# A change to a kernel

A Trainium2 kernel in raw Bass. Each change is traced through the code before it is run; then its result is given, and at the end why.

## The inputs

From the reference program:

~~~python
kernel_name = 'mk_prb_d2_jaxref_r8_2e6dd8'
~~~

The reference program's inputs, by name, type and shape:

~~~text
L0_attn_hidden_states: float32 [4, 512, 128]
L0_attn_wq: float32 [128, 1024]
L0_attn_wk: float32 [128, 1024]
L0_attn_wv: float32 [128, 1024]
L0_attn_wo: float32 [1024, 128]
L0_attn_W1: float32 [16, 64, 64]
L0_attn_b1: float32 [16, 1, 64]
L0_attn_theta: float32 [16, 64, 1]
L0_attn_theta_bias: float32 [16, 1, 1]
L0_attn_alpha: float32 [64]
L0_attn_gamma: float32 [16, 1, 64]
L0_attn_beta: float32 [16, 1, 64]
L0_ffn_Wg: float32 [128, 16]
L0_ffn_bg: float32 [16]
L0_ffn_w1: float32 [16, 128, 128]
L0_ffn_b1: float32 [16, 1]
L0_ffn_w2: float32 [16, 128, 128]
L0_ffn_b2: float32 [16, 1]
L0_ffn_w3: float32 [16, 128, 128]
L0_ffn_b3: float32 [16, 1]
L1_attn_Wq: float32 [128, 128]
L1_attn_Wk: float32 [128, 128]
L1_attn_Wv: float32 [128, 128]
L1_attn_Wo: float32 [128, 128]
L1_attn_bo: float32 [128]
L1_ffn_Wg: float32 [4, 128, 4]
L1_ffn_bg: float32 [4, 4]
L1_ffn_W1: float32 [4, 128, 512]
L1_ffn_b1: float32 [4, 512]
L1_ffn_W2: float32 [4, 512, 128]
L1_ffn_b2: float32 [4, 128]
~~~

## The kernel

This version passes the check below. Parts that the changes do not touch are left out, as marked.

~~~python
from contextlib import ExitStack
import concourse.bass as bass
from concourse import mybir
F32 = mybir.dt.float32
F32R = mybir.dt.float32r
ALU = mybir.AluOpType
ACT = mybir.ActivationFunctionType
AX_X = mybir.AxisListType.X
P = 128
B, S = 4, 512
NT = S // P
H, HD = 16, 64
NP = H // 2
K = 64
NC = S // K
D = H * HD
W = NP * HD
E0, TOP0 = 16, 32
AH, AD = 16, 8
QH = 4
NQ = AH // QH
E1, F1, R1 = 4, 512, 4
NF = F1 // P
CONST = {}
def constants(np):
    cols, at = [], 0
    def put(name, a):
        nonlocal at
        full = np.zeros((P, a.shape[1]), np.float32)
        full[:a.shape[0]] = a
        cols.append(full)
        CONST[name] = (at, a.shape[0], a.shape[1])
        at += a.shape[1]
    part = np.arange(P)
    put("ident", np.eye(P))
    half = (part[None, :] // K == np.arange(2)[:, None]).astype(np.float32)
    put("half", half)
    put("half_t", half.T)
    mean = np.zeros((P, NP, H))
    spread = np.zeros((H, NP, P))
    for p in range(NP):
        for hh in range(2):
            mean[hh * HD:(hh + 1) * HD, p, 2 * p + hh] = 1.0 / HD
            spread[2 * p + hh, p, hh * HD:(hh + 1) * HD] = 1.0
    put("mean", mean.reshape(P, NP * H))
    put("spread", spread.reshape(H, NP * P))
    put("token_rate", (1.0 / (part % K + 1))[:, None])
    put("slots", np.tile(np.arange(1, TOP0 + 1)[None], (P, 1)))
    low = (np.arange(E1)[None, :] < np.arange(E1)[:, None]).astype(np.float32)
    put("lower", np.tile(low.reshape(1, -1), (P, 1)))
    row = part % 32
    put("q_minus", -(((row >= 8) & (row < 16)) | (row == 25)).astype(np.float32)[:, None])
    put("k_minus", (-((row >= 16) & (row < 24)).astype(np.float32)
                    + ((row == 24) | (row == 25)))[:, None])
    put("k_ones", ((row == 24) | (row == 25)).astype(np.float32)[:, None])
    put("ln_eps", np.full((P, 1), 1e-5))
    put("ttt_eps", np.full((P, 1), 1e-6))
    return np.concatenate(cols, 1).astype(np.float32)
def build(nc, A, out, const_d, dbg=None):
    with ExitStack() as ctx:
        def sb(name, shape, dt=F32):
            return ctx.enter_context(nc.sbuf_tensor(name, shape, dt))
        def sem(name):
            return ctx.enter_context(nc.semaphore(name))
        bank = [ctx.enter_context(nc.psum_tensor(f"bank{n}", [P, 512], F32)) for n in range(8)]
        cst = sb("cst", [P, const_d.shape[1]])
        x1 = sb("x1", [P, B * NT, P])
        xsq = x1
        W2 = sb("W2", [P, E1, NF, P])
        w4 = sb("w4", [P, 4, P])
        b1r = sb("b1r", [E1 * NF, P])
        b2r = sb("b2r", [E1, P])
        boB = sb("boB", [P, P])
        Wg1 = sb("Wg1", [P, R1, E1])
        bgB = sb("bgB", [P, R1, E1])
        first_layer = ExitStack()
        def sb(name, shape, dt=F32):
            return first_layer.enter_context(nc.sbuf_tensor(name, shape, dt))
        PIECE = B * W
        arena = sb("arena", [P, 10 * PIECE])
        def piece(k, n=PIECE, off=0):
            return arena[:, k * PIECE + off:k * PIECE + off + n]
        def C(name):
            at, rows, width = CONST[name]
            return cst[0:rows, at:at + width]
# ... lines 86 to 121 left out
        XK = piece(2).rearrange("p (b a c) -> p b a c", b=B, a=NP)
        U = piece(3).rearrange("p (b w) -> p b w", b=B)
# ... lines 124 to 133 left out
        BE = B * E0
# ... lines 135 to 146 left out
        OH = piece(0, 2 * PIECE).rearrange("p (q t k) -> p q t k", q=2, t=NT)
        WP = piece(2).rearrange("p (t k) -> p t k", t=NT)
        WPT = piece(3, 4 * PIECE).rearrange("p (b g s) -> p b g s", b=B, g=E0 // 4)
# ... lines 150 to 152 left out
        o3 = piece(1).rearrange("p (g b d) -> p g b d", g=E0 // 4, b=B)
        first_layer.close()
        def sb(name, shape, dt=F32):
            return ctx.enter_context(nc.sbuf_tensor(name, shape, dt))
        QW = QH * 32
        W1r = sb("W1r", [P, E1, F1])
        W1h = sb("W1h", [P, E1, F1], F32R)
        W1l = sb("W1l", [P, E1, F1], F32R)
        wr = sb("wr", [P, 2, NQ, QW])
        wrh = sb("wrh", [P, 2, NQ, QW], F32R)
        wrl = sb("wrl", [P, 2, NQ, QW], F32R)
        wT4 = sb("wT4", [P, 4, P])
        b1c = sb("b1c", [P, E1 * NF])
        xn2 = sb("xn2", [P, B * NT, P])
        st2 = sb("st2", [P, 4, B * NT])
        xn2T = sb("xn2T", [P, B * S])
        cur = sb("cur", [P, NT, P])
        curT = sb("curT", [P, S])
        xH = sb("xH", [P, S], F32R)
        xL = sb("xL", [P, S], F32R)
        cH = sb("cH", [P, S], F32R)
        cL = sb("cL", [P, S], F32R)
        hi = sb("hi", [P, 2, S], F32R)
        kx = sb("kx", [P, 2, S], F32R)
        qx = sb("qx", [P, S], F32R)
        qm = sb("qm", [P, S], F32R)
        Mt = sb("Mt", [P, NT, QW])
        Vx = sb("Vx", [P, NT, AH, 32])
        ex = sb("ex", [P, 4, S])
        hb = sb("hb", [P, 4, S])
        ob = sb("ob", [P, S])
        den = sb("den", [P, 2, NT, QH])
        an = sb("an", [P, NT, P])
        aT = sb("aT", [P, S])
        lg = sb("lg", [P, NT, E1])
        lgx = sb("lgx", [P, 3, NT, E1 * E1])
        gt = sb("gt", [P, 8, NT * E1])
        cw = sb("cw", [P, NT, E1])
        cwT = sb("cwT", [E1, S])
        fin = sb("fin", [P, NT, P])
        sq_2 = sb("sq_2", [P, B * NT, P])
        ld_2, ld_1 = sem("ld_2"), sem("ld_1")
        l2_v, l2_a, l2_g = sem("l2_v"), sem("l2_a"), sem("l2_g")
        t2_p, t2_a, w2p, w2a, w2v = sem("t2_p"), sem("t2_a"), sem("w2p"), sem("w2a"), sem("w2v")
        N_L1 = ("cur_p", "cur_a", "cs_v", "cc_v", "pr_p", "pr_a", "pr_v", "v_p", "v_v", "s1_p", "s1_v", "mt_v", "h_p", "h_a", "w_p", "y_v",
                "pv_p", "o_a", "o_p", "o_v", "lg_p2", "lg_v2", "z_v", "e_a", "cw_v", "ct_p", "ct_a", "cb_p", "cb_v", "at2_p", "at2_a", "ao_p",
                "fin_v", "out_d", "v1")
        L_ = {n: sem("L" + n) for n in N_L1}
        ld_m = sem("ld_m")
        wg_v, lg_p, lg_v, ex_a, rk_v, rT_p, rT_a = (sem(n) for n in ("wg_v", "lg_p", "lg_v", "ex_a", "rk_v", "rT_p", "rT_a"))
        oh_v, wp_g, mj_p, mj_a, sc_p, x1_v = (sem(n) for n in ("oh_v", "wp_g", "mj_p", "mj_a", "sc_p", "x1_v"))
        ld_x, ld_c, ld_w, ld_s = sem("ld_x"), sem("ld_c"), sem("ld_w"), sem("ld_s")
        ln_sq, ln_sd, ln_xn = sem("ln_sq"), sem("ln_sd"), sem("ln_xn")
        tr_n, tr_c = sem("tr_n"), sem("tr_c")
        vs = sem("vs")
        gs = sem("gs")
        prep_v, prep_g, prep_a, prep_p = sem("prep_v"), sem("prep_g"), sem("prep_a"), sem("prep_p")
        lr_p, lr_v, lr_a, eta_v = sem("lr_p"), sem("lr_v"), sem("lr_a"), sem("eta_v")
        state_v = sem("state_v")
        N_UNIT = ("xnc_g", "pj_p", "pj_a", "z_p", "sqz_a", "ss_v", "sd_a", "xh_v", "t_g", "gx_v", "q_g", "s2_v",
                  "v_g", "w_v", "gw_g", "w1_v", "dw_p", "up_v", "zq_p", "zq_a", "var_p", "sdq_a", "rq_v",
                  "bc_p", "A_v", "at_p", "at_a", "s1_v", "a_v", "c_v", "zs_a")
        U_ = {n: sem(n) for n in N_UNIT}
        BASE = 1
        done = sem("done")
        block = ctx.enter_context(nc.Block())
        w3 = lambda t: t.rearrange("p (a h c) -> p a h c", a=NP, h=2)
        @block.sync
        def _(sp):
# ... lines 222 to 234 left out
            for n in range(3):
                sp.dma_start(ew[n][:, :, :], A[f"L0_ffn_w{n + 1}"].rearrange("e d o -> d e o")).then_inc(ld_m, 16)
                sp.dma_start(eb[:, n, :], A[f"L0_ffn_b{n + 1}"].rearrange("e o -> o e").broadcast_to([P, E0])).then_inc(ld_m, 16)
            sp.dma_start(W2[:, :, :, :], A["L1_ffn_W2"].rearrange("e (a q) h -> q e a h", q=P)).then_inc(ld_2, 16)
            for n, name in enumerate(("Wq", "Wk", "Wv", "Wo")):
                sp.dma_start(w4[:, n, :], A["L1_attn_" + name]).then_inc(ld_2, 16)
# ... lines 241 to 243 left out
            sp.dma_start(Wg1[:, :, :], A["L1_ffn_Wg"].rearrange("r h e -> h r e")).then_inc(ld_2, 16)
            sp.dma_start(bgB[:, :, :].rearrange("p r e -> p (r e)"), A["L1_ffn_bg"].rearrange("(a r) e -> a (r e)", a=1).broadcast_to([P, R1 * E1])).then_inc(ld_2, 16)
            sp.wait_ge(x1_v, B)
            sp.dma_start(W1r[:, :, :], A["L1_ffn_W1"].rearrange("e h f -> h e f")).then_inc(ld_1, 16)
# ... lines 248 to 252 left out
        N_W, N_S, N_M = 6, 16, 5 + 6
        N_2 = 10
        @block.scalar
        def _(act):
# ... lines 257 to 291 left out
            act.activation(rpT[:, :, :, :], bank[1][:, :].rearrange("p (k t r) -> p k t r", k=2, t=NT), ACT.Copy).then_inc(rT_a, 1)
            def evac(dst, m, n):
                act.wait_ge(U_["pj_p"], n + BASE)
                act.activation(dst, bank[2 + m % 2][:, :], ACT.Copy).then_inc(U_["pj_a"], 1)
            for b in range(B):
                evac(kT[:, b, :, :], b, b + 1)
            def chunk(i, last):
                def sqz_(b):
                    act.wait_ge(U_["z_p"], 4 * i + b + 1 + BASE)
                    act.activation(sqz[:, b % 2, :], bank[b % 2][:, :], ACT.Square).then_inc(U_["sqz_a"], 1)
                def xku(b):
                    if b == 0:
                        act.wait_ge(U_["dw_p"], 4 * i + BASE)
                    evac(XK[:, b, :, :], 2 * b, 16 * i + 4 + 2 * b + 1)
                    evac(U[:, b, :], 2 * b + 1, 16 * i + 4 + 2 * b + 2)
                def std(b):
                    act.wait_ge(U_["ss_v"], 4 * i + b + 1 + BASE)
                    act.activation(sm[:, b, 1, :], sm[:, b, 0, :], ACT.Sqrt, bias=C("ttt_eps"), scale=1.0 / HD).then_inc(U_["sd_a"], 1)
# ... lines 310 to 326 left out
                def zqs(b):
                    act.wait_ge(U_["zq_p"], 4 * i + b + 1 + BASE)
                    if b >= 2:
                        act.wait_ge(U_["var_p"], 4 * i + b - 1 + BASE)
                        act.wait_ge(U_["A_v"], 4 * i + b - 1 + BASE)
                    act.activation(sq2[:, b % 2, :], bank[b % 2][:, :], ACT.Square).then_inc(U_["zs_a"], 1)
                    act.wait_ge(U_["A_v"], 4 * i + BASE)
                    act.activation(zq[:, b % 2, :], bank[b % 2][:, :], ACT.Copy).then_inc(U_["zq_a"], 1)
                def stdq(b):
                    act.wait_ge(U_["var_p"], 4 * i + b + 1 + BASE)
                    act.activation(rq[:, b, 0, :], bank[7][0:H, b * K:(b + 1) * K], ACT.Sqrt, bias=C("ttt_eps")[0:H, :]).then_inc(U_["sdq_a"], 1)
                def att(b):
                    act.wait_ge(U_["at_p"], 4 * i + b + 1 + BASE)
                    act.activation(attnT[:, bass.ds(b * S + i * K, K)], bank[7][:, 256 + b * K:256 + (b + 1) * K], ACT.Identity,
                                   bias=bo0[:, :]).then_inc(U_["at_a"], 1)
# ... lines 342 to 382 left out
            act.activation(wT4[:, :, :], bank[0][:, :].rearrange("p (n c) -> p n c", n=4), ACT.Copy).then_inc(w2a, 1)
            act.activation(b1c[:, :], bank[1][:, 0:E1 * NF], ACT.Copy).then_inc(w2a, 1)
            for b in range(B):
                act.wait_ge(t2_p, b + 1)
                act.activation(xn2T[:, b * S:(b + 1) * S], bank[2 + b][:, :], ACT.Copy).then_inc(t2_a, 1)
            act.wait_ge(t2_a, B)
            act.sem_inc(L_["h_a"], 2)
            act.sem_inc(L_["pr_a"], 1)
            def batch(i):
                pr, hj = [0], [0]
                def part():
                    n = pr[0]
                    pr[0] += 1
                    is_k = n in (0, 2, 5, 8)
                    act.wait_ge(L_["pr_p"], 12 * i + n + 1 + BASE)
                    if is_k:
                        last = act.activation(hi[:, n % 2, :], bank[5 + n % 2][:, :], ACT.Identity, bias=C("k_ones"))
                    else:
                        last = act.activation(hi[:, n % 2, :], bank[5 + n % 2][:, :], ACT.Copy)
                    last.then_inc(L_["pr_a"], 1)
                def take(fn, dst, **kw):
                    n = hj[0]
                    hj[0] += 1
                    act.wait_ge(L_["h_p"], 8 * 16 * i + n + 1 + BASE)
                    act.activation(dst, bank[n % 2][:, :], fn, **kw).then_inc(L_["h_a"], 1)
                def gate(r):
                    act.wait_ge(L_["z_v"], R1 * i + r + 1 + BASE)
                    act.activation(gt[:, 1, :], gt[:, 0, :], ACT.Exp).then_inc(L_["e_a"], 1)
                def turned(r):
                    act.wait_ge(L_["ct_p"], R1 * i + r + 1 + BASE)
                    act.activation(cwT[:, :], bank[7][0:E1, :], ACT.Copy).then_inc(L_["ct_a"], 1)
                def hidden():
                    for n in range(E1 * NF):
                        if n >= 4:
                            act.wait_ge(L_["w_p"], WP * i + hid[0] * 16 + n - 3 + BASE)
                        elif hid[0]:
                            act.wait_ge(L_["w_p"], WP * i + hid[0] * 16 - 3 + n + BASE)
                        take(ACT.Gelu_apprx_tanh, hb[:, n % 4, :], bias=b1c[:, n:n + 1])
                    hid[0] += 1
                WP, hid = 16 * R1, [0]
                act.activation(curT[:, :], xn2T[:, bass.ds(i * S, S)], ACT.Copy).then_inc(L_["cur_a"], 1)
                part()
                part()
# ... lines 426 to 428 left out
                for j in range(NQ):
                    for _ in range(3 if j < NQ - 1 else 1):
                        part()
                    if j < NQ - 1:
                        act.wait_ge(L_["cur_p"], (R1 - 1) * i + j + 1 + BASE)
                        act.activation(curT[:, :], bank[7][:, :], ACT.Copy).then_inc(L_["cur_a"], 1)
                    for n in range(16):
                        m = 16 * j + n
# ... lines 437 to 452 left out
        def _(dve):
            n = [0]
            def link(ins):
                n[0] += 1
                ins.then_inc(vs, 1)
                dve.wait_ge(vs, n[0])
# ... lines 459 to 500 left out
            dve.wait_ge(lr_a, 1)
            dve.tensor_scalar(eta[:, :, :, :], eta[:, :, :, :], rate[:, :], None, ALU.mult).then_inc(eta_v, 1)
            dve.wait_ge(eta_v, 1)
            dve.wait_ge(ld_m, 16 * N_M)
# ... lines 505 to 512 left out
            dve.wait_ge(lg_p, 1)
            dve.tensor_scalar(lgt[:, :], bank[0][0:BE, :], bg0[:, :], None, ALU.add).then_inc(lg_v, 1)
            dve.wait_ge(lg_v, 1)
            for k in range(TOP0 // 8):
                left = lgt[:, :] if k == 0 else wrk[:, 0, :]
                link(dve.max(m8[:, k, :], left))
                if k == 0:
                    dve.tensor_scalar(es[:, 0:1], m8[:, 0, 0:1], -1.0, None, ALU.mult).then_inc(lg_v, 1)
                link(dve.match_replace(wrk[:, 0, :], m8[:, k, :], left, -3.0e38))
            dve.wait_ge(ex_a, 1)
# ... lines 523 to 525 left out
            link(dve.reciprocal(es[:, 2:3], es[:, 1:2]))
            dve.tensor_scalar(rkp[:, 1, :], rkp[:, 1, :], es[:, 2:3], None, ALU.mult).then_inc(rk_v, 1)
            g3 = lambda t: t.rearrange("p (a c) -> p a c", a=NP)
            per = lambda t: t.unsqueeze(2).broadcast_to([P, NP, HD])
            def chunk(i):
                def X(b):
                    u = 4 * i + b + 1
                    dve.wait_ge(U_["sqz_a"], u + BASE)
                    dve.tensor_reduce(sm[:, b, 0, :], g3(sqz[:, b % 2, :]), AX_X, ALU.add).then_inc(U_["ss_v"], 1)
                    dve.wait_ge(U_["sd_a"], u + BASE)
                    dve.reciprocal(sm[:, b, 2, :], sm[:, b, 1, :]).then_inc(U_["s1_v"], 1)
                    dve.wait_ge(U_["s1_v"], u + BASE)
                    dve.tensor_tensor(g3(xh[:, b, :]), g3(bank[b % 2][:, :]), per(sm[:, b, 2, :]), ALU.mult).then_inc(U_["xh_v"], 1)
                def G(b):
                    u = 4 * i + b + 1
                    dve.wait_ge(U_["t_g"], u + BASE)
                    dve.wait_ge(U_["pj_a"], 16 * i + 4 + 2 * b + 2 + BASE)
                    dve.tensor_tensor(gx[:, b, :], t1[:, b, :], U[:, b, :], ALU.add).then_inc(U_["gx_v"], 1)
                    dve.tensor_tensor(sm[:, b, 3, :], eta[:, bass.ds(i, 1), b, :].rearrange("p o a -> p (o a)"), sm[:, b, 2, :], ALU.mult).then_inc(U_["a_v"], 1)
                    dve.wait_ge(U_["gx_v"], u + BASE)
                    dve.tensor_reduce(sm[:, b, 4, :], g3(gx[:, b, :]), AX_X, ALU.add).then_inc(U_["c_v"], 1)
                    dve.wait_ge(U_["c_v"], 3 * (4 * i + b) + 1 + BASE)
                    dve.tensor_scalar(sm[:, b, 5, :], sm[:, b, 4, :], 1.0 / HD, None, ALU.mult).then_inc(U_["c_v"], 1)
                    dve.wait_ge(U_["c_v"], 3 * (4 * i + b) + 2 + BASE)
                    dve.tensor_tensor(g3(gw[:, b, :]), g3(gx[:, b, :]), per(sm[:, b, 5, :]), ALU.subtract).then_inc(U_["c_v"], 1)
                def R(b):
                    u = 4 * i + b + 1
                    dve.wait_ge(U_["q_g"], u + BASE)
                    dve.tensor_reduce(sm[:, b, 6, :], g3(t1[:, b, :]), AX_X, ALU.add).then_inc(U_["w1_v"], 1)
                    dve.wait_ge(U_["w1_v"], u + BASE)
                    dve.tensor_scalar(sm[:, b, 4, :], sm[:, b, 6, :], 1.0 / HD, None, ALU.mult).then_inc(U_["s2_v"], 1)
                def Wd(b):
                    u = 4 * i + b + 1
                    dve.wait_ge(U_["v_g"], u + BASE)
                    dve.wait_ge(U_["c_v"], 3 * (4 * i + b) + 3 + BASE)
                    dve.tensor_tensor(gw[:, b, :], gw[:, b, :], t1[:, b, :], ALU.subtract).then_inc(U_["w_v"], 1)
                def up(b):
                    dve.wait_ge(U_["dw_p"], 4 * i + b + 1 + BASE)
                    dve.tensor_tensor(Wst[:, b, :, :], Wst[:, b, :, :], g3(bank[4][:, :]), ALU.subtract).then_inc(U_["up_v"], 1)
                    dve.tensor_tensor(Bst[:, b, :], Bst[:, b, :], bank[5][0:2, :], ALU.subtract).then_inc(U_["up_v"], 1)
                def rqv(b):
                    dve.wait_ge(U_["sdq_a"], 4 * i + b + 1 + BASE)
                    dve.reciprocal(rq[:, b, 1, :], rq[:, b, 0, :]).then_inc(U_["rq_v"], 1)
                def Av(b):
                    dve.wait_ge(U_["bc_p"], 4 * i + b + 1 + BASE)
                    dve.wait_ge(U_["zq_a"], 4 * i + b + 1 + BASE)
                    dve.tensor_tensor(Am[:, b % 2, :], bank[6][:, :], zq[:, b % 2, :], ALU.mult).then_inc(U_["A_v"], 1)
# ... lines 573 to 592 left out
            link(dve.tensor_reduce(st2[:, 0, :], x1[:, :, :], AX_X, ALU.add))
            link(dve.tensor_scalar(st2[:, 3, :], st2[:, 0, :], 1.0 / P, None, ALU.mult))
            dve.tensor_tensor(xn2[:, :, :], x1[:, :, :], tok(st2[:, 3, :]), ALU.subtract).then_inc(l2_v, 1)
            dve.wait_ge(ld_1, 16)
# ... lines 597 to 610 left out
                last = dve.tensor_copy(wr[:, k, :, :].rearrange("p q (j c) -> p (q j) c", c=32)[:, :, 0:24].rearrange("p h (c d) -> p h c d", d=AD),
                                       wT4[:, k, :].rearrange("p (h d) -> p h d", d=AD).unsqueeze(2).broadcast_to([P, AH, 3, AD]))
            link(last)
            link(dve.tensor_copy(wrh[:, :, :, :], wr[:, :, :, :]))
            dve.tensor_tensor(wrl[:, :, :, :], wr[:, :, :, :], wrh[:, :, :, :], ALU.subtract).then_inc(w2v, 1)
            dve.wait_ge(w2v, 3)
            dve.memset(Vx[:, :, :, AD:AD + 1], 1.0).then_inc(w2v, 1)
            dve.wait_ge(w2v, 5)
            for name, v in (("pr_v", 2), ("s1_v", 2)):
                dve.sem_inc(L_[name], v)
            def batch(i):
                n1, pr, s1 = [0], [0], [0]
                def link(ins):
                    n1[0] += 1
                    ins.then_inc(L_["v1"], 1)
                    dve.wait_ge(L_["v1"], V1 * i + n1[0] + BASE)
                def split(H_, L_2, k):
                    dve.wait_ge(L_["cur_a"], R1 * i + k + 1 + BASE)
                    link(dve.tensor_copy(H_[:, :], curT[:, :]))
                    dve.tensor_tensor(L_2[:, :], curT[:, :], H_[:, :], ALU.subtract).then_inc(L_["cs_v"], 1)
                def part():
                    n = pr[0]
                    pr[0] += 1
                    is_k = n in (0, 2, 5, 8)
                    dst = kx[:, (0, 0, 1, 1, 1, 0, 0, 0, 1, 1, 1, 1)[n], :] if is_k else (qm if n in (4, 7, 10, 11) else qx)[:, :]
                    dve.wait_ge(L_["pr_a"], 12 * i + n + 2 + BASE)
                    dve.scalar_tensor_tensor(out=dst, in0=hi[:, n % 2, :], scalar=C("k_minus" if is_k else "q_minus"),
                                             in1=bank[5 + n % 2][:, :], op0=ALU.mult, op1=ALU.add).then_inc(L_["pr_v"], 1)
                def smax():
                    n = s1[0]
                    s1[0] += 1
                    t, h = n % 16 // QH, n % QH
                    dve.wait_ge(L_["s1_p"], 64 * i + n + 1 + BASE)
                    dve.tensor_reduce(Mt[:, t, 32 * h + 24:32 * h + 25], bank[3 + n % 2][:, :], AX_X, ALU.max, negate=True).then_inc(L_["s1_v"], 1)
                def maxima(j):
                    dve.wait_ge(L_["s1_v"], 64 * i + 16 * (j + 1) + 2 + BASE)
                    m = Mt[:, :, :].rearrange("p t (h c) -> p t h c", c=32)
                    dve.tensor_copy(m[:, :, :, 25:26], m[:, :, :, 24:25]).then_inc(L_["mt_v"], 1)
                def gate(r):
                    n = R1 * i + r + 1
                    dve.wait_ge(L_["lg_p2"], n + BASE)
                    b16 = bank[7][:, 0:NT * E1].rearrange("p (t e) -> p t e", e=E1)
                    dve.tensor_tensor(lg[:, :, :], b16, bgB[:, r, :].unsqueeze(1).broadcast_to([P, NT, E1]), ALU.add).then_inc(L_["lg_v2"], 1)
                    dve.wait_ge(L_["lg_v2"], n + BASE)
                    other = lg[:, :, :].unsqueeze(2).broadcast_to([P, NT, E1, E1])
                    own = lg[:, :, :].unsqueeze(3).broadcast_to([P, NT, E1, E1])
                    sq = lambda k: lgx[:, k, :, :].rearrange("p t (e f) -> p t e f", e=E1)
                    g2 = lambda k: gt[:, k, :]
                    g3_ = lambda k: gt[:, k, :].rearrange("p (t e) -> p t e", e=E1)
                    one = lambda k: gt[:, k, 0:NT]
                    per = lambda k: gt[:, k, 0:NT].unsqueeze(2).broadcast_to([P, NT, E1])
                    dve.tensor_tensor(sq(0), other, own, ALU.is_gt)
                    link(dve.tensor_tensor(sq(1), other, own, ALU.is_equal))
                    link(dve.tensor_reduce(one(2), lg[:, :, :], AX_X, ALU.max))
                    dve.tensor_tensor(g3_(0), lg[:, :, :], per(2), ALU.subtract).then_inc(L_["z_v"], 1)
                    link(dve.tensor_tensor(lgx[:, 2, :, :], lgx[:, 1, :, :], C("lower").unsqueeze(1).broadcast_to([P, NT, E1 * E1]), ALU.mult))
                    link(dve.tensor_tensor(lgx[:, 1, :, :], lgx[:, 0, :, :], lgx[:, 2, :, :], ALU.add))
                    link(dve.tensor_reduce(g3_(3), sq(1), AX_X, ALU.add))
                    link(dve.tensor_scalar(g2(4), g2(3), 2.0, None, ALU.is_lt))
                    dve.wait_ge(L_["e_a"], n + BASE)
                    link(dve.tensor_tensor(g2(5), g2(1), g2(4), ALU.mult))
                    link(dve.tensor_reduce(one(6), g3_(5), AX_X, ALU.add))
                    link(dve.reciprocal(one(7), one(6)))
                    dve.tensor_tensor(cw[:, :, :], g3_(5), per(7), ALU.mult).then_inc(L_["cw_v"], 1)
                def bias(r):
                    dve.wait_ge(L_["cb_p"], R1 * i + r + 1 + BASE)
                    dve.wait_ge(L_["cc_v"], i + 1 + BASE)
                    if r:
                        dve.wait_ge(L_["y_v"], 16 * i + 4 * r + BASE)
                    dve.tensor_tensor(cur[:, :, :], bank[7][:, :].rearrange("p (t d) -> p t d", t=NT), cur[:, :, :], ALU.add).then_inc(L_["cb_v"], 1)
                def expert(r, e):
                    dve.wait_ge(L_["w_p"], 64 * i + 16 * r + 4 * e + 4 + BASE)
                    dve.wait_ge(L_["cb_v"], R1 * i + r + 1 + BASE)
                    if e:
                        dve.wait_ge(L_["y_v"], 16 * i + 4 * r + e + BASE)
                    for t in range(NT):
                        last = dve.scalar_tensor_tensor(out=cur[:, t, :], in0=bank[2][:, t * P:(t + 1) * P], scalar=cw[:, t, e:e + 1],
                                                        in1=cur[:, t, :], op0=ALU.mult, op1=ALU.add)
                    last.then_inc(L_["y_v"], 1)
                dve.tensor_copy(cur[:, :, :], xn2[:, bass.ds(i * NT, NT), :]).then_inc(L_["cc_v"], 1)
                split(xH, xL, 0)
                part()
                part()
                dve.wait_ge(L_["v_p"], i + 1 + BASE)
                dve.tensor_copy(Vx[:, :, :, 0:AD], bank[7][:, :].rearrange("p (t h d) -> p t h d", t=NT, d=AD)).then_inc(L_["v_v"], 1)
                gate(0)
                bias(0)
                for n in range(16):
                    smax()
                    if n % 4 == 0 and n:
                        expert(0, n // 4 - 1)
                expert(0, E1 - 1)
                maxima(0)
                for j in range(NQ):
                    for _ in range(3 if j < NQ - 1 else 1):
                        part()
                    if j < NQ - 1:
                        split(cH, cL, j + 1)
                    if j < NQ - 1:
                        for n in range(16):
                            smax()
# ... lines 712 to 716 left out
                    o4 = bank[7][:, :].rearrange("p (t h c) -> p t h c", t=NT, c=32)
                    link(dve.tensor_scalar(den[:, 0, :, :], o4[:, :, :, AD:AD + 1].rearrange("p t h o -> p t (h o)"), 1e-8, None, ALU.add))
                    link(dve.reciprocal(den[:, 1, :, :], den[:, 0, :, :]))
                    dve.tensor_tensor(an[:, :, j * 32:(j + 1) * 32].rearrange("p t (h d) -> p t h d", d=AD), o4[:, :, :, 0:AD],
# ... lines 721 to 725 left out
                dve.wait_ge(L_["ao_p"], i + 1 + BASE)
                dve.wait_ge(L_["y_v"], 16 * i + 16 + BASE)
                dve.wait_ge(L_["out_d"], 16 * i + BASE)
                link(dve.tensor_tensor(fin[:, :, :], bank[7][:, :].rearrange("p (t d) -> p t d", t=NT), cur[:, :, :], ALU.add))
                link(dve.tensor_tensor(fin[:, :, :], fin[:, :, :], boB[:, :].unsqueeze(1).broadcast_to([P, NT, P]), ALU.add))
                dve.tensor_tensor(fin[:, :, :], fin[:, :, :], x1[:, bass.ds(i * NT, NT), :], ALU.add).then_inc(L_["fin_v"], 1)
# ... lines 732 to 737 left out
            def xc(i):
                pool.tensor_copy(xnc[:, :, :], xnT[:, :].rearrange("p (b s) -> p b s", b=B)[:, :, bass.ds(i * K, K)]).then_inc(U_["xnc_g"], 1)
# ... lines 740 to 746 left out
                def t(b):
                    pool.wait_ge(U_["xh_v"], 4 * i + b + 1 + BASE)
                    pool.tensor_tensor(t1[:, b, :], xh[:, b, :], gg[:, :], ALU.mult).then_inc(U_["t_g"], 1)
                def q(b):
                    pool.wait_ge(U_["gx_v"], 4 * i + b + 1 + BASE)
                    pool.tensor_tensor(t1[:, b, :], gx[:, b, :], xh[:, b, :], ALU.mult).then_inc(U_["q_g"], 1)
                def v(b):
                    pool.wait_ge(U_["s2_v"], 4 * i + b + 1 + BASE)
                    pool.tensor_tensor(g3(t1[:, b, :]), g3(xh[:, b, :]), per(sm[:, b, 4, :]), ALU.mult).then_inc(U_["v_g"], 1)
                def wa(b):
                    pool.wait_ge(U_["w_v"], 4 * i + b + 1 + BASE)
                    pool.tensor_tensor(g3(gw[:, b, :]), g3(gw[:, b, :]), per(sm[:, b, 3, :]), ALU.mult).then_inc(U_["gw_g"], 1)
# ... lines 759 to 770 left out
        def _(pe):
# ... lines 772 to 805 left out
            last.then_inc(rT_p, 1)
            def fill(k, n, parts, bias=None):
                if n is not None:
                    pe.wait_ge(U_["pj_a"], n + BASE)
                to = bank[2 + k % 2]
                if bias is not None:
                    pe.matmul(to[:, :], half, bias, start=True, stop=False, skip_group_check=True)
                for dst, lhs, rhs in parts:
                    last = pe.matmul(dst(to), lhs, rhs, start=(bias is None), stop=True, skip_group_check=True)
                last.then_inc(U_["pj_p"], 1)
            def heads(w, b, at):
                return [(lambda to, a=a: to[:, a * K:(a + 1) * K], w[:, a * P:(a + 1) * P], xnT[:, bass.ds(at, K)]) for a in range(NP)]
            def tokens(w, b):
                return [(lambda to, hh=hh: to[hh * 64:hh * 64 + 64, :], xnc[:, b, :], w3(w[:, :])[:, :, hh, :]) for hh in range(2)]
# ... lines 820 to 824 left out
            def chunk(i, last_chunk):
                def blocks(to, lhs, rhs, start):
                    for a in range(NP):
                        for hh in range(2):
                            r = slice(hh * 64, hh * 64 + 64)
                            last = pe.matmul(to[r, a * 64:a * 64 + 64], lhs(r, a), rhs(r, a), start=start, stop=True, skip_group_check=True)
                    return last
                def Z(b):
                    pe.wait_ge(U_["pj_a"], 16 * i + b + 1 + BASE)
                    if b == 0:
                        pe.wait_ge(U_["up_v"], 8 * i + BASE)
                    if b < 2:
                        pe.wait_ge(U_["zq_a"], 4 * i + BASE)
                    else:
                        pe.wait_ge(U_["xh_v"], 4 * i + b - 1 + BASE)
                    to = bank[b % 2]
                    pe.matmul(to[:, :], half, Bst[:, b, :], start=True, stop=False, skip_group_check=True)
                    blocks(to, lambda r, a: kT[r, b, a, :], lambda r, a: Wst[r, b, a, :], False).then_inc(U_["z_p"], 1)
                def xku(b):
                    if b == 0:
                        pe.wait_ge(U_["xnc_g"], i + 1 + BASE)
                    fill(0, 16 * i + 3 + 2 * b, tokens(wk, b))
                    fill(1, 16 * i + 4 + 2 * b, tokens(wu, b), gbeta[:, :])
                def dW(b):
                    pe.wait_ge(U_["gw_g"], 4 * i + b + 1 + BASE)
                    pe.wait_ge(U_["up_v"], 8 * i + 2 * b + BASE)
                    pe.matmul(bank[5][0:2, :], half_t, gw[:, b, :], start=True, stop=True)
                    blocks(bank[4], lambda r, a: XK[r, b, a, :], lambda r, a: gw[r, b, a * 64:a * 64 + 64], True).then_inc(U_["dw_p"], 1)
                def Zq(b):
# ... lines 854 to 859 left out
                    for a in range(NP):
                        for hh in range(2):
                            r = slice(hh * 64, hh * 64 + 64)
                            to = bank[b % 2][r, a * 64:a * 64 + 64]
                            pe.matmul(to, Bst[:, b, a * 64:a * 64 + 64], half[:, r], start=True, stop=False, skip_group_check=True)
                            last = pe.matmul(to, Wst[r, b, a, :], qT[r, b, a, :], start=False, stop=True, skip_group_check=True)
                    last.then_inc(U_["zq_p"], 1)
                def var(b):
                    pe.wait_ge(U_["zs_a"], 4 * i + b + 1 + BASE)
                    if b in (1, 2):
                        pe.wait_ge(U_["sdq_a"], 4 * i + b + BASE)
                    else:
                        pe.wait_ge(U_["at_a"], 4 * i + b // 3 + BASE)
                    for a in range(NP):
                        last = pe.matmul(bank[7][0:H, b * K:(b + 1) * K], mean[:, a, :], sq2[:, b % 2, a * K:(a + 1) * K],
                                         start=(a == 0), stop=(a == NP - 1), skip_group_check=True)
                    last.then_inc(U_["var_p"], 1)
                def bcast(b):
                    pe.wait_ge(U_["rq_v"], 4 * i + b + 1 + BASE)
                    pe.wait_ge(U_["A_v"], 4 * i + b + BASE)
                    for a in range(NP):
                        last = pe.matmul(bank[6][:, a * K:(a + 1) * K], spread[:, a, :], rq[:, b, 1, :], start=True, stop=True, skip_group_check=True)
                    last.then_inc(U_["bc_p"], 1)
                def att(b):
                    pe.wait_ge(U_["A_v"], 4 * i + b + 1 + BASE)
                    if b < 2:
                        pe.wait_ge(U_["sdq_a"], 4 * i + 3 + b + BASE)
                    else:
                        pe.wait_ge(U_["at_a"], 4 * i + b + BASE)
                    to = bank[7][:, 256 + b * K:256 + (b + 1) * K]
                    for a in range(NP):
                        pe.matmul(to, wog[:, a, :], Am[:, b % 2, a * K:(a + 1) * K], start=(a == 0), stop=False, skip_group_check=True)
                    pe.matmul(to, Wqo[:, :], xnT[:, bass.ds(b * S + i * K, K)], start=False, stop=True, skip_group_check=True).then_inc(U_["at_p"], 1)
                Z(0), Z(1), xku(0), xku(1), Z(2), Z(3), xku(2), xku(3)
                for b in range(B):
                    fill(b, 16 * i + 11 + b, heads(wq, b, b * S + i * K))
                if not last_chunk:
                    for b in range(B):
                        fill(b, 16 * i + 15 + b, heads(wk, b, b * S + (i + 1) * K))
# ... lines 899 to 904 left out
            def job(parts):
                n = jobs[0]
                jobs[0] += 1
                if n >= 4:
                    pe.wait_ge(mj_a, n - 3)
                for dst, lhs, rhs, start, stop in parts:
                    last = pe.matmul(bank[n % 4][dst], lhs, rhs, start=start, stop=stop, skip_group_check=True)
                last.then_inc(mj_p, 1)
            pe.wait_ge(U_["at_a"], 4 * NC + BASE)
            for b in range(B):
                pe.wait_ge(oh_v, b + 1)
                job([((slice(0, P), slice(0, S)), xn[:, b * NT + t, :], OH[:, b % 2, t, :], t == 0, t == NT - 1) for t in range(NT)])
                pe.wait_ge(wp_g, b + 1)
                for g in range(E0 // 4):
# ... lines 919 to 928 left out
            for g in range(E0 // 4):
                job([((slice(0, P), slice(j * P, (j + 1) * P)), ew[0][:, 4 * g + j, :], tokT[:, :, 4 * g + j, :], True, True) for j in range(4)])
            for g in range(E0 // 4):
                pe.wait_ge(mj_a, n0 + g + 1)
                job([((slice(0, P), slice(j * P, (j + 1) * P)), ew[1][:, 4 * g + j, :], h1[:, 4 * g + j, :], True, True) for j in range(4)])
            for g in range(E0 // 4):
                pe.wait_ge(mj_a, n0 + 4 + g + 1)
                job([((slice(32 * j, 32 * j + 32), slice(b * P, (b + 1) * P)), h2[:, 4 * g + j, b * 32:(b + 1) * 32], ew[2][:, 4 * g + j, :], True, True)
                     for b in range(B) for j in range(4)])
            pe.wait_ge(mj_a, n0 + 12)
            for b in range(B):
                for t in range(NT):
                    to = bank[4 + b][:, t * P:(t + 1) * P]
                    pe.matmul(to, attnT[:, b * S + t * P:b * S + (t + 1) * P], ident, start=True, stop=False, skip_group_check=True)
                    for g in range(E0 // 4):
                        last = pe.matmul(to, WPT[:, b, g, t * P:(t + 1) * P], o3[:, g, b, :], start=False, stop=(g == E0 // 4 - 1), skip_group_check=True)
                last.then_inc(sc_p, 1)
            pe.wait_ge(ld_2, 16 * N_2)
            for n in range(4):
                pe.transpose(bank[0][:, n * P:(n + 1) * P], w4[:, n, :], ident)
            pe.transpose(bank[1][:, 0:E1 * NF], b1r[:, :], ident[0:E1 * NF, 0:E1 * NF]).then_inc(w2p, 1)
            pe.wait_ge(l2_v, 3)
            pe.wait_ge(x1_v, B)
# ... lines 952 to 955 left out
            pe.wait_ge(t2_a, B)
            pe.wait_ge(w2v, 5)
            pe.wait_ge(w2a, 2)
            def mm3(to, lh, ll, rh, rl, start=True, stop=True):
                pe.matmul(to, lh, rh, start=start, stop=False, skip_group_check=True)
                pe.matmul(to, ll, rh, start=False, stop=False, skip_group_check=True)
                return pe.matmul(to, lh, rl, start=False, stop=stop, skip_group_check=True)
            def batch(i):
                pr, s1, hj, pv, wj, yj = [0], [0], [0], [0], [0], [0]
                def project(kind, j, maxima=False):
                    n = pr[0]
                    pr[0] += 1
                    pe.wait_ge(L_["pr_v"], 12 * i + n + 1 + BASE)
                    to = bank[5 + n % 2]
                    last = mm3(to[:, :], wrh[:, kind, j, :], wrl[:, kind, j, :], xH[:, :], xL[:, :], stop=not maxima)
                    if maxima:
                        pe.wait_ge(L_["mt_v"], NQ * i + j + 1 + BASE)
                        for t in range(NT):
                            last = pe.matmul(to[:, t * P:(t + 1) * P], Mt[:, t, :], ident, start=False, stop=True, skip_group_check=True)
                    last.then_inc(L_["pr_p"], 1)
                def scores():
                    n = s1[0]
                    s1[0] += 1
                    j, t, h = n // 16, n % 16 // QH, n % QH
                    r = slice(32 * h, 32 * h + 32)
                    if n % 16 == 0:
                        pe.wait_ge(L_["pr_v"], 12 * i + (2, 4, 7, 10)[j] + 2 + BASE)
                    pe.wait_ge(L_["s1_v"], 64 * i + n + 1 + BASE)
                    pe.matmul(bank[3 + n % 2][:, :], qx[r, t * P:(t + 1) * P], kx[r, j % 2, :], start=True, stop=True).then_inc(L_["s1_p"], 1)
                def turned_scores(j, n):
                    m = hj[0]
                    hj[0] += 1
                    t, h = n // QH, n % QH
                    r = slice(32 * h, 32 * h + 32)
                    if n == 0:
                        pe.wait_ge(L_["pr_v"], 12 * i + (5, 8, 11, 12)[j] + 2 + BASE)
                    pe.wait_ge(L_["h_a"], 128 * i + m + 1 + BASE)
                    pe.matmul(bank[m % 2][:, :], kx[r, j % 2, t * P:(t + 1) * P], qm[r, :], start=True, stop=True).then_inc(L_["h_p"], 1)
                def values(j, n):
                    t, h = n // QH, n % QH
                    if n == 0:
                        pe.wait_ge(L_["v_v"], i + 1 + BASE)
                        pe.wait_ge(L_["y_v"], 16 * i + 4 * (j + 1) + BASE)
                    pe.wait_ge(L_["h_a"], 128 * i + 32 * j + 16 + n + 3 + BASE)
                    pe.matmul(bank[2][32 * h:32 * h + 32, :], Vx[:, t, QH * j + h, :], ex[:, n % 4, :], start=(t == 0), stop=(t == NT - 1),
                              skip_group_check=True).then_inc(L_["pv_p"], 1)
                def hidden(r, n):
                    m = hj[0]
                    hj[0] += 1
                    e, a = n // NF, n % NF
                    h_, l_ = (xH, xL) if r == 0 else (cH, cL)
                    if n == 0:
                        pe.wait_ge(L_["cs_v"], R1 * i + r + 1 + BASE)
                    pe.wait_ge(L_["h_a"], 128 * i + m + 1 + BASE)
                    c = slice(a * P, (a + 1) * P)
                    mm3(bank[m % 2][:, :], W1h[:, e, c], W1l[:, e, c], h_[:, :], l_[:, :]).then_inc(L_["h_p"], 1)
                def outputs(r, n):
                    e, a = n // NF, n % NF
                    if n == 0 and r:
                        pe.wait_ge(L_["o_a"], NQ * i + r + BASE)
                    elif n == 0:
                        pe.wait_ge(L_["o_a"], NQ * i + BASE)
                    if a == 0:
                        pe.wait_ge(L_["y_v"], 16 * i + 4 * r + e + BASE)
                    pe.wait_ge(L_["h_a"], 128 * i + 32 * r + n + 3 + BASE)
                    for t in range(NT):
                        last = pe.matmul(bank[2][:, t * P:(t + 1) * P], hb[:, n % 4, t * P:(t + 1) * P], W2[:, e, a, :],
                                         start=(a == 0 and t == 0), stop=(a == NF - 1), skip_group_check=True)
                    last.then_inc(L_["w_p"], 1)
                def logits(r):
                    if r:
                        pe.wait_ge(L_["cur_a"], R1 * i + r + 1 + BASE)
                    else:
                        pe.wait_ge(L_["v_v"], i + 1 + BASE)
                    for t in range(NT):
                        last = pe.matmul(bank[7][:, t * E1:(t + 1) * E1], curT[:, t * P:(t + 1) * P], Wg1[:, r, :], start=True, stop=True, skip_group_check=True)
                    last.then_inc(L_["lg_p2"], 1)
                def turn_weights(r):
                    pe.wait_ge(L_["cw_v"], R1 * i + r + 1 + BASE)
                    for t in range(NT):
                        last = pe.transpose(bank[7][0:E1, t * P:(t + 1) * P], cw[:, t, :], ident)
                    last.then_inc(L_["ct_p"], 1)
                def biases(r):
                    pe.wait_ge(L_["ct_a"], R1 * i + r + 1 + BASE)
                    if r:
                        pe.wait_ge(L_["o_v"], NQ * i + r + BASE)
                    for t in range(NT):
                        last = pe.matmul(bank[7][:, t * P:(t + 1) * P], cwT[:, t * P:(t + 1) * P], b2r[:, :], start=True, stop=True, skip_group_check=True)
                    last.then_inc(L_["cb_p"], 1)
                pe.wait_ge(L_["cs_v"], R1 * i + 1 + BASE)
                project(1, 0)
                project(0, 0)
                pe.wait_ge(L_["fin_v"], i + BASE)
                for t in range(NT):
                    last = pe.matmul(bank[7][:, t * P:(t + 1) * P], curT[:, t * P:(t + 1) * P], wT4[:, 2, :], start=True, stop=True, skip_group_check=True)
                last.then_inc(L_["v_p"], 1)
                logits(0)
                turn_weights(0)
                biases(0)
                def mlp(r, with_scores):
                    for n in range(E1 * NF + 1):
                        if n < E1 * NF:
                            hidden(r, n)
                            if with_scores:
                                scores()
                        if n:
                            outputs(r, n - 1)
                mlp(0, True)
                for j in range(NQ):
# ... lines 1065 to 1068 left out
                    if j < NQ - 1:
                        pe.wait_ge(L_["y_v"], 16 * i + 4 * (j + 1) + BASE)
                        pe.wait_ge(L_["cb_v"], R1 * i + j + 1 + BASE)
                        for t in range(NT):
                            last = pe.transpose(bank[7][:, t * P:(t + 1) * P], cur[:, t, :], ident)
                        last.then_inc(L_["cur_p"], 1)
                    for n in range(17):
                        if n < 16:
                            turned_scores(j, n)
                        if n < 16 and j < NQ - 1:
                            scores()
                        if n:
                            values(j, n - 1)
                        if n == 3 and j < NQ - 1:
                            logits(j + 1)
                        if n == 13 and j < NQ - 1:
                            turn_weights(j + 1)
                    pe.wait_ge(L_["o_a"], NQ * i + j + 1 + BASE)
                    if j < NQ - 1:
                        pe.wait_ge(L_["ct_a"], R1 * i + j + 2 + BASE)
                    for t in range(NT):
                        last = pe.transpose(bank[7][:, t * P:(t + 1) * P], ob[:, t * P:(t + 1) * P], ident)
# ... lines 1091 to 1104 left out
_INS = ["L0_attn_hidden_states", "L0_attn_wq", "L0_attn_wk", "L0_attn_wv", "L0_attn_wo", "L0_attn_W1", "L0_attn_b1", "L0_attn_theta",
# ... lines 1106 to 1108 left out
def kernel(**inputs):
# ... lines 1110 to 1115 left out
    for name in _INS:
        a = _np.ascontiguousarray(inputs[name])
        arrays[f"in_{name}"] = a
        aps[name] = nc.dram_tensor(f"in_{name}", a.shape, _mybir.dt.from_np(a.dtype), kind="ExternalInput").ap()
    c = constants(_np)
    arrays["constants"] = c
    const_d = nc.dram_tensor("constants", c.shape, _mybir.dt.float32, kind="ExternalInput").ap()
    out = nc.dram_tensor("out_0", (B, S, P), _mybir.dt.float32, kind="ExternalOutput").ap()
# ... lines 1124 to 1127 left out
~~~

## The check

Each version is built for the chip and then run in the instruction-level simulator with its race detector on. The run must end, and the outputs must be finite and agree with the reference within bounds. A version can fail by a data race, a semaphore race, a deadlock, NaN or inf, wrong values, a read of memory that it has not written, or a refusal by the build. The simulator fills memory that was never written with NaN and refuses most reads of bytes that still belong to an earlier tile. The race detector takes semaphore waits and drains, with what follows from them, as order. Queue order serves between TensorE's matmuls and transposes, except in the row-tile case below; on another engine it does not order a compute instruction's write after an earlier compute instruction's read, whatever the distance. It also counts as data races, when nothing orders them, two engines on one PSUM bank and 32-partition quadrant, reads included; two matmuls from different row tiles of one tiling mode into one bank and quadrant; and two Pool instructions in which different Q7 cores both read or both write the same 16 partitions, the cores being counted from each operand's start partition. A wait on an engine's compute instruction covers its earlier compute instructions. Most reads of SBUF or PSUM bytes last written under another tensor's name are refused, padding included.

## Change 1, to the kernel above

~~~diff
--- before.py
+++ after.py
@@ -53,6 +53,8 @@
     put("k_minus", (-((row >= 16) & (row < 24)).astype(np.float32)
                     + ((row == 24) | (row == 25)))[:, None])
     put("k_ones", ((row == 24) | (row == 25)).astype(np.float32)[:, None])
+    put("even", ((part // 32) % 2 == 0).astype(np.float32)[:, None])
+    put("odd", ((part // 32) % 2 == 1).astype(np.float32)[:, None])
     put("ln_eps", np.full((P, 1), 1e-5))
     put("ttt_eps", np.full((P, 1), 1e-6))
     return np.concatenate(cols, 1).astype(np.float32)
@@ -174,8 +176,9 @@
         cL = sb("cL", [P, S], F32R)
         hi = sb("hi", [P, 2, S], F32R)
         kx = sb("kx", [P, 2, S], F32R)
-        qx = sb("qx", [P, S], F32R)
-        qm = sb("qm", [P, S], F32R)
+        qf = sb("qf", [P, S])
+        qx = sb("qx", [P, 2, S], F32R)
+        qm = sb("qm", [P, 2, S], F32R)
         Mt = sb("Mt", [P, NT, QW])
         Vx = sb("Vx", [P, NT, AH, 32])
         ex = sb("ex", [P, 4, S])
@@ -194,7 +197,7 @@
         ld_2, ld_1 = sem("ld_2"), sem("ld_1")
         l2_v, l2_a, l2_g = sem("l2_v"), sem("l2_a"), sem("l2_g")
         t2_p, t2_a, w2p, w2a, w2v = sem("t2_p"), sem("t2_a"), sem("w2p"), sem("w2a"), sem("w2v")
-        N_L1 = ("cur_p", "cur_a", "cs_v", "cc_v", "pr_p", "pr_a", "pr_v", "v_p", "v_v", "s1_p", "s1_v", "mt_v", "h_p", "h_a", "w_p", "y_v",
+        N_L1 = ("cur_p", "cur_a", "cs_v", "cc_v", "pr_p", "pr_a", "pr_v", "qs_v", "v_p", "v_v", "s1_p", "s1_v", "mt_v", "h_p", "h_a", "w_p", "y_v",
                 "pv_p", "o_a", "o_p", "o_v", "lg_p2", "lg_v2", "z_v", "e_a", "cw_v", "ct_p", "ct_a", "cb_p", "cb_v", "at2_p", "at2_a", "ao_p",
                 "fin_v", "out_d", "v1")
         L_ = {n: sem("L" + n) for n in N_L1}
@@ -632,10 +635,17 @@
                     n = pr[0]
                     pr[0] += 1
                     is_k = n in (0, 2, 5, 8)
-                    dst = kx[:, (0, 0, 1, 1, 1, 0, 0, 0, 1, 1, 1, 1)[n], :] if is_k else (qm if n in (4, 7, 10, 11) else qx)[:, :]
+                    dst = kx[:, (0, 0, 1, 1, 1, 0, 0, 0, 1, 1, 1, 1)[n], :] if is_k else qf[:, :]
                     dve.wait_ge(L_["pr_a"], 12 * i + n + 2 + BASE)
+                    if not is_k:
+                        dve.wait_ge(L_["qs_v"], 8 * i + sum(m not in (0, 2, 5, 8) for m in range(n)) + BASE)
                     dve.scalar_tensor_tensor(out=dst, in0=hi[:, n % 2, :], scalar=C("k_minus" if is_k else "q_minus"),
                                              in1=bank[5 + n % 2][:, :], op0=ALU.mult, op1=ALU.add).then_inc(L_["pr_v"], 1)
+                    if not is_k:
+                        q = qm if n in (4, 7, 10, 11) else qx
+                        dve.wait_ge(L_["pr_v"], 12 * i + n + 3 + BASE)
+                        dve.tensor_scalar(q[:, 0, :], qf[:, :], C("even"), None, ALU.mult)
+                        dve.tensor_scalar(q[:, 1, :], qf[:, :], C("odd"), None, ALU.mult).then_inc(L_["qs_v"], 1)
                 def smax():
                     n = s1[0]
                     s1[0] += 1
@@ -684,7 +694,7 @@
                     if e:
                         dve.wait_ge(L_["y_v"], 16 * i + 4 * r + e + BASE)
                     for t in range(NT):
-                        last = dve.scalar_tensor_tensor(out=cur[:, t, :], in0=bank[2][:, t * P:(t + 1) * P], scalar=cw[:, t, e:e + 1],
+                        last = dve.scalar_tensor_tensor(out=cur[:, t, :], in0=bank[2 if e % 2 == 0 else 7][:, t * P:(t + 1) * P], scalar=cw[:, t, e:e + 1],
                                                         in1=cur[:, t, :], op0=ALU.mult, op1=ALU.add)
                     last.then_inc(L_["y_v"], 1)
                 dve.tensor_copy(cur[:, :, :], xn2[:, bass.ds(i * NT, NT), :]).then_inc(L_["cc_v"], 1)
@@ -977,20 +987,20 @@
                     n = s1[0]
                     s1[0] += 1
                     j, t, h = n // 16, n % 16 // QH, n % QH
-                    r = slice(32 * h, 32 * h + 32)
+                    r = slice(64 * (h // 2), 64 * (h // 2) + 64)
                     if n % 16 == 0:
-                        pe.wait_ge(L_["pr_v"], 12 * i + (2, 4, 7, 10)[j] + 2 + BASE)
+                        pe.wait_ge(L_["qs_v"], 8 * i + (1, 2, 4, 6)[j] + BASE)
                     pe.wait_ge(L_["s1_v"], 64 * i + n + 1 + BASE)
-                    pe.matmul(bank[3 + n % 2][:, :], qx[r, t * P:(t + 1) * P], kx[r, j % 2, :], start=True, stop=True).then_inc(L_["s1_p"], 1)
+                    pe.matmul(bank[3 + n % 2][:, :], qx[r, h % 2, t * P:(t + 1) * P], kx[r, j % 2, :], start=True, stop=True).then_inc(L_["s1_p"], 1)
                 def turned_scores(j, n):
                     m = hj[0]
                     hj[0] += 1
                     t, h = n // QH, n % QH
-                    r = slice(32 * h, 32 * h + 32)
+                    r = slice(64 * (h // 2), 64 * (h // 2) + 64)
                     if n == 0:
-                        pe.wait_ge(L_["pr_v"], 12 * i + (5, 8, 11, 12)[j] + 2 + BASE)
+                        pe.wait_ge(L_["qs_v"], 8 * i + (3, 5, 7, 8)[j] + BASE)
                     pe.wait_ge(L_["h_a"], 128 * i + m + 1 + BASE)
-                    pe.matmul(bank[m % 2][:, :], kx[r, j % 2, t * P:(t + 1) * P], qm[r, :], start=True, stop=True).then_inc(L_["h_p"], 1)
+                    pe.matmul(bank[m % 2][:, :], kx[r, j % 2, t * P:(t + 1) * P], qm[r, h % 2, :], start=True, stop=True).then_inc(L_["h_p"], 1)
                 def values(j, n):
                     t, h = n // QH, n % QH
                     if n == 0:
@@ -1015,11 +1025,14 @@
                         pe.wait_ge(L_["o_a"], NQ * i + r + BASE)
                     elif n == 0:
                         pe.wait_ge(L_["o_a"], NQ * i + BASE)
-                    if a == 0:
-                        pe.wait_ge(L_["y_v"], 16 * i + 4 * r + e + BASE)
+                    if a == 0 and e >= 2:
+                        pe.wait_ge(L_["y_v"], 16 * i + 4 * r + e - 1 + BASE)
+                    if n == NF:
+                        pe.wait_ge(L_["cb_v"], R1 * i + r + 1 + BASE)
                     pe.wait_ge(L_["h_a"], 128 * i + 32 * r + n + 3 + BASE)
+                    to = bank[2 if e % 2 == 0 else 7]
                     for t in range(NT):
-                        last = pe.matmul(bank[2][:, t * P:(t + 1) * P], hb[:, n % 4, t * P:(t + 1) * P], W2[:, e, a, :],
+                        last = pe.matmul(to[:, t * P:(t + 1) * P], hb[:, n % 4, t * P:(t + 1) * P], W2[:, e, a, :],
                                          start=(a == 0 and t == 0), stop=(a == NF - 1), skip_group_check=True)
                     last.then_inc(L_["w_p"], 1)
                 def logits(r):
~~~

### Trace

1. Hunks in order.
   - `constants`: two [P,1] columns, `even` and `odd`, placed before `ln_eps`.
   - Buffers: new `qf` [P,S] F32; `qx` and `qm` become [P,2,S] F32R.
   - Semaphores: `qs_v` joins `N_L1`.
   - DVE `part`: q results go to `qf`, then two masked products go to `q[:,0]` and `q[:,1]`; waits on `qs_v` and `pr_v`.
   - DVE `expert`: odd e reads bank 7 instead of bank 2.
   - PE `scores` and `turned_scores`: 64-row slices, plane h % 2, waits on `qs_v`.
   - PE `outputs`: odd e writes bank 7; the `y_v` wait becomes e >= 2 with count e-1; a `cb_v` wait at n == NF.

2. Constants and space. `put` advances `at`, and `C(name)` looks up `CONST`, so the later columns move consistently. `const_d.shape[1]` sizes `cst`. Growth is 2 KiB each for `qf`, `qx`, `qm`, plus 8 bytes. The printed outer and second-layer tensors come to roughly 153 KiB before the change and 159 KiB after, against about 208 KiB usable. Space closes.

3. Do the masks select the right head? Row group h is 32h..32h+31. `even` is 1 on groups 0 and 2, `odd` on 1 and 3. For h=1 the slice is 0:64 and the plane is 1: rows 32..63 are kept and rows 0..31 are zero. For h=2: 64:128, plane 0, rows 64..95 kept. For h=3: plane 1, rows 96..127. The other head's `kx` rows meet exact zeros. Could 0 times NaN appear? The old 32-row contraction already consumed every row of each group of both `kx` and `qx`, and the projections write all 128 rows, so all are finite operands in the passing version. Values agree.

4. Rounding. Before, `scalar_tensor_tensor` wrote F32R directly; now it writes F32 into `qf`, and the product by 1.0 is written as F32R. The hi or lo row is rounded once, at the same place. The matmul operands stay F32R on both sides. The [P,1] F32 scalar beside an SBUF input is a legal DVE operand, and everything starts at partition 0. Nothing changes numerically.

5. `part` counts. k parts are n = 0,2,5,8; q parts are 1,3,4,6,7,9,10,11, eight per batch, matching `8 * i`. At n=1 the sum is 0, so the wait asks for the previous batch's last increment. At n=6 the sum is 3 (1,3,4 done). At n=11 it is 7. Each wait covers both earlier reads of `qf`, since the increment sits on the second product and a wait covers the engine's earlier instructions. So the write after read on `qf` is ordered.
   Read after write on `qf`: `pr_v` starts 2 ahead by `dve.sem_inc`, and part n makes it n+3; the wait is `12 * i + n + 3 + BASE`, exactly its own increment. The Trainium skill warns that a same-engine read after write on VectorE needs a semaphore; this wait supplies it. The two products write different planes and need no order between them.

6. Is `qs_v` raised to BASE? The lines giving `L_` semaphores their BASE are left out; `qs_v` is created in the same `L_` dictionary by the same comprehension. The printed lines do not show a per-name list for it, so no failure can be read here.

7. Do the PE waits name the right q part? `scores` waits for (1,2,4,6): `qx` comes from n=1,3,6,9, which are the 1st, 2nd, 4th and 6th q parts. `turned_scores` waits for (3,5,7,8): `qm` from n=4,7,10,11, which are the 3rd, 5th, 7th and 8th. The old wait also covered `kx`. Its parts 0,2,5,8 each precede the matching `qx` part on DVE, so the `qs_v` increment covers them. Closed by the position of the increment.

8. Can DVE overwrite `qx` or `qm` while PE reads? At n=3 DVE waits `pr_a` 12i+5, ACT's copy after `pr_p` of project 3. That project follows all sixteen scores of `mlp(0, True)` in the PE queue, where matmuls complete in program order. For `qm` at n=7, project 7 follows `turned_scores(0, 15)`. At the next batch n=1 follows every earlier PE reader likewise. The two products come after the `pr_a` wait, so this order covers them too.

9. Row tiles. `scores` n=0..3 uses tiles 0,0,64,64 and banks 3,4,3,4. Bank 3 meets both tiles, n=0 and n=2, but n=2 waits `s1_v` 64i+3+BASE, which after the initial 2 means `smax` 0 is done. `turned_scores` uses banks m%2 with `h_a` 128i+m+1+BASE, initial 2, so m=2 waits for the take of m=0. Neither pair overlaps. K=64 starts at partition 0 or 64, both legal positions.

10. Bank 7 at r=0. PE order: value projection, `logits(0)`, `turn_weights(0)`, `biases(0)`, then `mlp`. The first odd write is n=4, after `cb_v` R1*i+1: DVE's `bias(0)` has read bank 7. That bias depends on `cb_p`, through `ct_a` and `cw_v`, so ACT's and DVE's earlier bank-7 reads are finished too. The `cb_v` wait cannot block, since `biases(0)` is issued before `mlp(0)`.

11. Expert ring. e=2 writes bank 2 after `y_v` 16i+4r+1: expert 0 has read bank 2. e=3 writes bank 7 after `y_v` +2: expert 1 has read it. e=0 lost its `y_v` wait: is bank 2 free? For r=1, `values(0,0)` waited `y_v` 16i+4 before writing bank 2, and `outputs` n=0 waits `o_a` NQ*i+1 for the evacuation. For r=0, i=1, `o_a` NQ covers `values(3)`. Closed by those two waits. At e=1, r=1, expert 3 of r=0 read bank 7; PE has already waited `y_v` 16i+4 before its `cur` transposes.
    While DVE reads bank 2 for e=0, PE writes bank 7, and the reverse for e=1: separate banks.

12. After `mlp(r)`, who next writes bank 7? For r=0..2 the `cur` transposes wait `y_v` 16i+4(j+1). For r=3 there are no transposes, but `values(3,0)` waits `y_v` 16i+16 before the `ob` transposes. Lines 1091 to 1104 and 712 to 725 are partly left out; the printed `biases` waits `o_v` NQ*i+r, so the DVE read of `o4` precedes later bank-7 writes.

13. Accumulation in bank 7: `start` only at a=0, t=0. M is 128, so per the Trainium skill the whole bank in all four quadrants has its written bits cleared; t=1..3 overwrite, and a=1..3 add. No other group enters bank 7 until expert 1 or 3 has read it.

14. Deadlock. In `mlp(0)`, `outputs` n=8 waits for expert 0, which DVE runs after smax 4; that needs score 4 and w_p 4, both issued earlier on PE. Output 12 waits for expert 1, after smax 8, with w_p 8 already issued. `scores` at n=9 needs smax 7, before expert 1. For `cw`, DVE's next `gate` rewrites it only after `logits(j+1)`, behind PE's `y_v` wait, so removing waits in `outputs` does not unorder it. No cycle appears.

15. Weighing. No fault was met in the printed lines. The riskiest new access is the odd experts' write to bank 7, closed on entry by `if n == NF: pe.wait_ge(L_["cb_v"], ...)` and on exit by the `y_v` waits before the `cur` transposes and in `values`. What remains uncertain is the unseen BASE set-up of `qs_v` and the hidden bank-7 tail. The forecast is a pass.

Verdict before the run: it passes the check (chance of passing: 86 in 100).

### Result

The version passed the check.

## Why change 1 passed

A near version failed with a data race:

~~~text
RaceCondition: Single-core race (core 0)
WRITE(qf) without proper synchronization with prior op READ(qf) which is DVE instruction #635, but this WRITE is only synchronized with DVE instructions through #633.
Prior Instruction I-2014 : DVE TensorScalarPtr out=[dt.float32r@qx_set+512:[[1024, 128], [1, 512]]] in=[dt.float32@qf_set:[[512, 128], [1, 512]], dt.float32@cst_set+1463:[[1466, 128], [1, 1]]] op0=AluOpType.mult reverse0=False op1=AluOpType.bypass reverse1=False apply_transpose=False is_tensor_scalar_addr=False is_scalar_tensor_tensor=False is_tensor_tensor_scan=False negate_second_output=False  update:S[Lqs_v]++1
[cut]
~~~

From that version to this one:

~~~diff
--- before.py
+++ after.py
@@ -638,4 +638,6 @@
                     dst = kx[:, (0, 0, 1, 1, 1, 0, 0, 0, 1, 1, 1, 1)[n], :] if is_k else qf[:, :]
                     dve.wait_ge(L_["pr_a"], 12 * i + n + 2 + BASE)
+                    if not is_k:
+                        dve.wait_ge(L_["qs_v"], 8 * i + sum(m not in (0, 2, 5, 8) for m in range(n)) + BASE)
                     dve.scalar_tensor_tensor(out=dst, in0=hi[:, n % 2, :], scalar=C("k_minus" if is_k else "q_minus"),
                                              in1=bank[5 + n % 2][:, :], op0=ALU.mult, op1=ALU.add).then_inc(L_["pr_v"], 1)
~~~

The place most easily broken is the single-slot `qf`. Each q part writes it, and two `tensor_scalar` products then read it. The next q part must not overwrite it before the second product has read it.

The line that holds this is `dve.wait_ge(L_["qs_v"], 8 * i + sum(m not in (0, 2, 5, 8) for m in range(n)) + BASE)`. The second product carries the `qs_v` increment, so the wait covers both reads.

The near version differs only by lacking that wait and its `if`. Its message names a WRITE of `qf` against DVE instruction #635, a product into `qx_set+512` (plane 1) that updates `Lqs_v`. The write was ordered only through #633, likely the part's own `scalar_tensor_tensor`, covered by the `pr_v` wait.

The pair is likely a `qx` part and the `qm` part right after it, such as n=3 and n=4. Project 4 waits `pr_v` 12i+5+BASE, which part 2 already meets, so no chain through PE and ACT covers part 3's products. Between n=1 and n=3 such a chain exists, because the scores wait on `qs_v`.

The deciding rule is the check's: queue order on an engine other than TensorE does not order a compute instruction's write after an earlier compute instruction's read.

On a chip. No chip run of this version is shown, and a pass in the simulator leaves that open.

The trace in hindsight. The forecast was right. Step 5 decided it: it counted the `qs_v` wait and found that it covers both reads of `qf`, the hazard that the near run shows.

Step 2 is false in "roughly 153 KiB before the change and 159 KiB after": the printed outer and second-layer tensors add up to about 149 and 155 KiB. The growth and the conclusion stand.

Step 6 left the BASE set-up of `qs_v` open, in unprinted lines; the pass settles that for the simulator. Step 8 places projects 3 and 7 in the PE queue although the lines at the head of that loop are left out. Step 12 likewise leans on a partly unseen bank-7 tail, and no race was reported there.

To carry over. When a change routes results through a one-slot scratch buffer on VectorE, check that each rewrite is ordered after the last read of the previous contents, by a wait that covers that read, directly or through other engines, or by an explicit drain; for this check, queue order there does not serve.
